# A change to a kernel

A Trainium2 kernel in raw Bass. Each change is traced through the code before it is run; then its result is given, and at the end why.

## The inputs

From the reference program:

~~~python
kernel_name = 'mk_adj_resnorm_d4_adj_r2_b1f5b5'
~~~

The reference program's inputs, by name, type and shape:

~~~text
x: float32 [128, 128, 128]
adj: float32 [128, 128, 128]
nodemask: float32 [128, 128]
L0_gnn_W: float32 [128, 128]
L0_gnn_bias: float32 [128]
L0_gnn_prelu_a: float32 []
L1_gnn_weight: float32 [128, 128]
L1_gnn_bias: float32 [128]
L2_gnn_weight: float32 [5, 128, 128]
L2_gnn_w_ih: float32 [384, 128]
L2_gnn_w_hh: float32 [384, 128]
L2_gnn_b_ih: float32 [384]
L2_gnn_b_hh: float32 [384]
L3_gnn_W1: float32 [5, 128, 256]
L3_gnn_b1: float32 [5, 256]
L3_gnn_W2: float32 [5, 256, 128]
L3_gnn_b2: float32 [5, 128]
L3_gnn_fusion_w: float32 [5]
~~~

## The kernel

This version passes the check below. Parts that the changes do not touch are left out, as marked.

~~~python
from contextlib import ExitStack
import concourse.bass as bass
from concourse import mybir
ALU = mybir.AluOpType
ACT = mybir.ActivationFunctionType
F32 = mybir.dt.float32
F32R = mybir.dt.float32r
F16 = mybir.dt.float16
AX_X = mybir.AxisListType.X
P = 128
EPS = 1e-5
RUNS = [[(0, 25)], [(0, 9)], [(0, 1), (9, 6)], [(6, 3), (12, 3)], [(3, 3), (9, 3)]]
SIZES = [sum(n for _, n in runs) for runs in RUNS]
OFFS = [sum(SIZES[:g]) for g in range(len(SIZES))]
SLOTS = sum(SIZES)
NODES = SIZES[0]
NG = len(RUNS)
SQ = [n * n for n in SIZES]
SQ_OFFS = [sum(SQ[:g]) for g in range(NG)]
def graph_stack_kernel(nc, x, adj, nodemask, w0, bias0, prelu_a, w1, bias1, gw, w_ih, w_hh,
                       b_ih, b_hh, l3_w1, l3_b1, l3_w2, l3_b2, fusion_w, out):
    B, N, D = x.shape
    L = gw.shape[0]
    G4 = 4
    STEPS_A = B // G4
    ITERS = B // (2 * G4)
    GC = 16
    STEPS_C = B // GC
    PAIRS = GC // 2
    GATE = 3 * D
    HC = l3_w1.shape[2] // P
    CS = GC * SLOTS
    SMALL = 6 + NG + NG * HC
    assert N == P and D == P
    an_dram = nc.dram_tensor("an_dram", (B, sum(SQ)), F32, kind="Internal").ap()
    adj_nm = adj.rearrange("s n m -> n s m")
    x_nm = x.rearrange("s n d -> n s d")
    out_nm = out.rearrange("s n d -> n s d")
    ctx = ExitStack()
    with ctx:
        def sem(name):
            return ctx.enter_context(nc.semaphore(name))
        def sb(name, shape, dt=F32, scope=ctx):
            return scope.enter_context(nc.sbuf_tensor(name, shape, dt))
        x2 = sb("x2", [P, B * D])
        ident = sb("ident", [P, P])
        w0_sb = sb("w0_sb", [P, D])
        w1_sb = sb("w1_sb", [P, D])
        bias0_bc = sb("bias0_bc", [P, D])
        bias1_bc = sb("bias1_bc", [P, D])
        alpha = sb("alpha", [P, 1])
        smallT = sb("smallT", [P, SMALL])
        bih, bhh = smallT[:, 0:3], smallT[:, 3:6]
        b2T, b1T = smallT[:, 6:6 + NG], smallT[:, 6 + NG:SMALL]
        nbz = sb("nbz", [P, 1])
        brz = sb("brz", [P, 2])
        maskT = sb("maskT", [P, B])
        half = sb("half", [P, GC])
        eps = sb("eps", [P, GC])
        wx_hi = sb("wx_hi", [P, L * GATE], F32R)
        wx_lo = sb("wx_lo", [P, L * GATE], F32R)
        wh_hi = sb("wh_hi", [P, GATE], F32R)
        wh_lo = sb("wh_lo", [P, GATE], F32R)
        v1 = sb("v1", [P, NG * HC * P])
        v2 = sb("v2", [P, NG * HC * P])
        nw = sb("nw", [P, NG])
        nwb2 = sb("nwb2", [P, NG])
        anT = sb("anT", [P, sum(SQ)])
        psum = ctx.enter_context(nc.psum_tensor("psum", [P, 8 * 512], F32))
        bank = [psum[:, i * 512:(i + 1) * 512] for i in range(8)]
        sa = ExitStack()
        sc_raw = sb("wraw", [P, (2 * 3 + L) * P], scope=sa)
        wT = sb("wT", [P, (3 + L) * P], scope=sa)
        mask_sb = sb("mask_sb", [P, P], scope=sa)
        small = sb("small", [SMALL, P], scope=sa)
        fw = sb("fw", [P, NG], scope=sa)
        fmx = sb("fmx", [P, 1], scope=sa)
        fsum = sb("fsum", [P, 1], scope=sa)
        adj25 = sb("adj25", [P, NODES * NODES], scope=sa)
        cmp_a = sb("cmp_a", [P, sum(SQ)], scope=sa)
        deg = sb("deg", [P, SLOTS], scope=sa)
        deg0 = sb("deg0", [P, SLOTS], scope=sa)
        dinv = sb("dinv", [P, SLOTS], scope=sa)
        half53 = sb("half53", [P, SLOTS], scope=sa)
        ADJ = [sb(f"adj{i}", [P, G4 * N], scope=sa) for i in range(4)]
        X0 = [sb(f"x0_{i}", [P, G4 * D], scope=sa) for i in range(4)]
        ADJT = [sb(f"adjT{i}", [P, G4 * N], scope=sa) for i in range(4)]
        X1 = [sb(f"x1_{i}", [P, G4 * D], scope=sa) for i in range(4)]
        YT0 = sb("yT0", [P, G4 * N], scope=sa)
        YT1 = sb("yT1", [P, G4 * N], scope=sa)
        U = sb("u", [P, G4 * D], scope=sa)
        V = sb("v", [P, G4 * D], scope=sa)
        WS0 = [sb(f"ws0_{i}", [P, G4 * D], scope=sa) for i in range(2)]
        WS1 = [sb(f"ws1_{i}", [P, G4 * D], scope=sa) for i in range(2)]
        X1B = [sb(f"x1b{i}", [P, G4 * D], scope=sa) for i in range(2)]
        ST0, ST1 = (sb(f"st{i}", [P, G4 * 6], scope=sa) for i in range(2))
        MV0 = [sb(f"mv0_{i}", [P, G4 * 2], scope=sa) for i in range(2)]
        MV1 = [sb(f"mv1_{i}", [P, G4 * 2], scope=sa) for i in range(2)]
        VE0, VE1 = (sb(f"ve{i}", [P, G4], scope=sa) for i in range(2))
        RS0 = [sb(f"rs0_{i}", [P, G4], scope=sa) for i in range(2)]
        RS1 = [sb(f"rs1_{i}", [P, G4], scope=sa) for i in range(2)]
        sa.close()
# ... lines 103 to 105 left out
        ADJR = [sb(f"adjr{s}", [P, G4 * N], scope=sbb) for s in range(2)]
        A16 = [sb(f"a16_{s}", [P, G4 * N], F16, scope=sbb) for s in range(2)]
        X2S = [sb(f"x2s{s}", [P, G4 * D], scope=sbb) for s in range(2)]
        HT = [sb(f"ht{s}", [P, G4 * N], scope=sbb) for s in range(2)]
        HT_HI = [sb(f"hth{s}", [P, G4 * N], F32R, scope=sbb) for s in range(2)]
        HT_LO = [sb(f"htl{s}", [P, G4 * N], F32R, scope=sbb) for s in range(2)]
        PT_HI = [sb(f"pth{s}", [P, G4 * N], F32R, scope=sbb) for s in range(2)]
        PT_LO = [sb(f"ptl{s}", [P, G4 * N], F32R, scope=sbb) for s in range(2)]
        HN_HI = [sb(f"hnh{s}", [P, G4 * D], F16, scope=sbb) for s in range(2)]
        HN_LO = [sb(f"hnl{s}", [P, G4 * D], F16, scope=sbb) for s in range(2)]
        RT = [sb(f"rt{s}", [P, G4 * N], scope=sbb) for s in range(2)]
        ZW = [sb(f"zw{s}", [P, G4 * N], scope=sbb) for s in range(2)]
        ZH = [sb(f"zh{s}", [P, G4 * N], scope=sbb) for s in range(2)]
        WB = [sb(f"wb{s}", [P, G4 * N], scope=sbb) for s in range(2)]
        YB = [sb(f"yb{s}", [P, G4 * D], scope=sbb) for s in range(2)]
        STB = [sb(f"stb{s}", [P, G4 * 6], scope=sbb) for s in range(2)]
        MVB = [sb(f"mvb{s}", [P, G4 * 2], scope=sbb) for s in range(2)]
        VEB = [sb(f"veb{s}", [P, G4], scope=sbb) for s in range(2)]
        RSB = [sb(f"rsb{s}", [P, G4], scope=sbb) for s in range(2)]
        sbb.close()
        X3S = sb("x3s", [P, PAIRS * D])
        SP_T = sb("sp_t", [P, CS])
        HID = [sb(f"hid{c}", [P, CS]) for c in range(HC)]
        TT = sb("tt", [P, CS])
        TN = sb("tn", [P, PAIRS * P])
        OT = sb("ot", [P, CS])
        YO = sb("yo", [P, 2 * GC * D])
        STC = sb("stc", [P, GC * 6])
        MVC = sb("mvc", [P, 2 * GC * 2])
        VEC = sb("vec", [P, GC])
        RSC = sb("rsc", [P, 2 * GC])
        NMC = sb("nmc", [P, 2 * GC])
# ... lines 138 to 140 left out
        w_ld_misc = sem("w_ld_misc")
        w_ident = sem("w_ident")
        w_consts = sem("w_consts")
# ... lines 144 to 150 left out
        w_pow = sem("w_pow")
        an_st = sem("an_st")
        n2_zero = sem("n2_zero")
        l3_ld = sem("l3_ld")
        a_ld = [sem(f"a_ld{i}") for i in range(4)]
        a_tadj = sem("a_tadj")
        a_adjT = sem("a_adjT")
        a_y0, a_yT0, a_z0 = sem("a_y0"), sem("a_yT0"), sem("a_z0")
        a_y1, a_yT1, a_z1 = sem("a_y1"), sem("a_yT1"), sem("a_z1")
        a_u, a_m, a_v, a_w0 = sem("a_u"), sem("a_m"), sem("a_v"), sem("a_w0")
        a_w1 = sem("a_w1")
        a_bs0, a_mv0, a_ve0, a_rs0 = sem("a_bs0"), sem("a_mv0"), sem("a_ve0"), sem("a_rs0")
        a_bs1, a_mv1, a_ve1, a_rs1 = sem("a_bs1"), sem("a_mv1"), sem("a_ve1"), sem("a_rs1")
        a_x1, a_x1b, a_x2 = sem("a_x1"), sem("a_x1b"), sem("a_x2")
        def sem2(name):
            return [sem(f"{name}{s}") for s in range(2)]
        b_ldx, b_lda, b_a16 = sem2("b_ldx"), sem2("b_lda"), sem2("b_a16")
        b_t0, b_h0 = sem2("b_t0"), sem2("b_h0")
        b_hnh, b_hnl, b_hth, b_htl = sem2("b_hnh"), sem2("b_hnl"), sem2("b_hth"), sem2("b_htl")
# ... lines 170 to 186 left out
        def steps_a(role):
            last_lag = 4
            total = STEPS_A + last_lag
            def peeled(k):
                role(k, k % 4, lambda lag: 0 <= k - lag < STEPS_A)
            return peeled, total
        def run_a(eng, role):
            peeled, total = steps_a(role)
            for k in range(4):
                peeled(k)
            with eng.Fori(1, STEPS_A // 4) as j:
                for m in range(4):
                    role(j * 4 + m, m, lambda lag: True)
            for k in range(STEPS_A, total):
                peeled(k)
        items = [(s, l) for l in range(L) for s in range(2)]
        def run_b(eng, half_step):
            def item(i, it):
                n = len(items)
                at = it + i // n
                if isinstance(at, int) and not 0 <= at < ITERS:
                    return None
                return (*items[i % n], at)
            def half(j, it):
                second = item(j, it)
                tails = [t if t and t[1] == L - 1 else None for t in (item(j - 1, it), item(j - 2, it), item(j - 3, it))]
                after = item(j + 2, it) if second and second[1] == L - 1 else None
                half_step(item(j + 1, it), second, tails, after)
            def body(it):
                for j in range(len(items)):
                    half(j, it)
# ... lines 218 to 224 left out
        def run_c(eng, step):
            for k in range(4):
                step(k, k % 2, lambda lag: k - lag >= 0)
            with eng.Fori(2, STEPS_C // 2) as j:
                for m in range(2):
                    step(j * 2 + m, m, lambda lag: True)
            for k in range(STEPS_C, STEPS_C + 3):
                step(k, k % 2, lambda lag: k - lag < STEPS_C)
        def wait_apart(eng, signal, value):
            eng.wait_ge(w_ident, 2)
            eng.wait_ge(signal, value)
        def slots(t, g):
            return t.rearrange("p (s c) -> p s c", c=SLOTS)[:, :, OFFS[g]:OFFS[g] + SIZES[g]]
        def slots2(lo, g):
            two = psum[:, lo * 512:(lo + 2) * 512].rearrange("p (b x) -> p b x", b=2)[:, :, 0:GC // 2 * SLOTS]
            return two.rearrange("p b (s c) -> p b s c", c=SLOTS)[:, :, :, OFFS[g]:OFFS[g] + SIZES[g]]
        def by_group(lo, g):
            c = GC * (OFFS[g] - NODES) if g else 0
            return bank[lo + (g > 0)][:, c:c + GC * SIZES[g]]
        def grp(t, g):
            return t[:, GC * OFFS[g]:GC * (OFFS[g] + SIZES[g])]
        def per_graph(ap, g):
            return ap.rearrange("p (s n) -> p s n", n=SIZES[g])
        def cols(t, i):
            return t[:, i * P:(i + 1) * P]
        def bc4(t):
            return t[:, :].unsqueeze(1).to_broadcast([P, G4, D])
        def v4(t):
            return t.rearrange("p (s d) -> p s d", s=G4)
        @block.sync
        def _(sp):
# ... lines 256 to 259 left out
            sp.dma_start(sc_raw[:, 6 * P:(6 + L) * P].rearrange("p (g d) -> p g d", g=L),
                         gw.rearrange("l p d -> p l d")).then_inc(w_ld_tr, 16)
            sp.dma_start(mask_sb[:, :], nodemask).then_inc(w_ld_tr, 16)
            sp.dma_start(small[0:3, :], b_ih.rearrange("(g p) -> g p", p=P)).then_inc(w_ld_tr, 16)
            sp.dma_start(small[3:6, :], b_hh.rearrange("(g p) -> g p", p=P)).then_inc(w_ld_tr, 16)
            sp.dma_start(small[6:6 + NG, :], l3_b2).then_inc(w_ld_tr, 16)
            sp.dma_start(small[6 + NG:SMALL, :], l3_b1.rearrange("g (c p) -> (g c) p", p=P)).then_inc(w_ld_tr, 16)
            sp.dma_start(w0_sb[:, :], w0).then_inc(w_ld_misc, 16)
            sp.dma_start(w1_sb[:, :], w1).then_inc(w_ld_misc, 16)
            sp.dma_start(bias0_bc[:, :], bias0.partition_broadcast(P)).then_inc(w_ld_misc, 16)
            sp.dma_start(bias1_bc[:, :], bias1.partition_broadcast(P)).then_inc(w_ld_misc, 16)
            sp.dma_start(alpha[:, :], prelu_a.partition_broadcast(P)).then_inc(w_ld_misc, 16)
            def load_a(k, m, has):
                if not has(0):
                    return
                if not (isinstance(k, int) and k < 4):
                    sp.wait_ge(a_w0, k - 3)
                sp.dma_start(v4(ADJ[m][:, :]), adj_nm[:, bass.ds(k * G4, G4), :]).then_inc(a_ld[m], 16)
                sp.dma_start(v4(X0[m][:, :]), x_nm[:, bass.ds(k * G4, G4), :]).then_inc(a_ld[m], 16)
            for k in range(4):
                load_a(k, k, lambda lag: True)
            sp.dma_start(adj25[:, :].rearrange("s (i j) -> s i j", i=NODES),
                         adj[:, 0:NODES, 0:NODES]).then_inc(w_ld_a25, 16)
            sp.dma_start(fw[:, :], fusion_w.partition_broadcast(P)).then_inc(w_ld_fw, 16)
            sp.dma_start(v1[:, :].rearrange("p (g e) -> p g e", g=NG),
                         l3_w1.rearrange("g p e -> p g e")).then_inc(w_ld_misc, 16)
            sp.dma_start(v2[:, :].rearrange("p (g c d) -> p g c d", g=NG, c=HC),
                         l3_w2.rearrange("g (c p) d -> p g c d", p=P)).then_inc(w_ld_misc, 16)
            with sp.Fori(1, STEPS_A // 4) as j:
                for m in range(4):
                    load_a(j * 4 + m, m, lambda lag: True)
            def load_b(s, it):
                if not (isinstance(it, int) and it == 0):
                    sp.wait_ge(b_t0[s], it)
                    sp.wait_ge(b_hnl[s], L * it - (L - 1))
                    sp.wait_ge(b_a16[s], it)
                q = it * 2 + s
                sp.dma_start(X2S[s][:, :], x2[:, bass.ds(q * G4 * D, G4 * D)]).then_inc(b_ldx[s], 16)
                sp.dma_start(v4(ADJR[s][:, :]), adj_nm[:, bass.ds(q * G4, G4), :]).then_inc(b_lda[s], 16)
            sp.wait_ge(w_v, W_AN)
            sp.dma_start(an_dram, anT[:, :]).then_inc(an_st, 16)
            sp.wait_ge(a_x2, STEPS_A)
            for s in range(2):
                load_b(s, 0)
# ... lines 304 to 344 left out
        @block.gpsimd
        def _(pool):
            nc.gpsimd.memset(ident[:, :], 0.0).then_inc(w_ident, 1)
            pool.wait_ge(w_ident, 1)
            nc.gpsimd.affine_select(out=ident[:, :], in_=ident[:, :], compare_op=ALU.not_equal, fill=1.0,
                                    base=0, pattern=[[-1, P]], channel_multiplier=1).then_inc(w_ident, 1)
            nc.gpsimd.memset(half[:, :], -0.5).then_inc(w_consts, 1)
            nc.gpsimd.memset(half53[:, :], -0.5).then_inc(w_consts, 1)
            nc.gpsimd.memset(eps[:, :], EPS).then_inc(w_consts, 1)
            pool.wait_ge(w_consts, 3)
            pool.wait_ge(w_v, W_DEG)
            nc.gpsimd.tensor_tensor(dinv[:, :], deg[:, :], half53[:, :], ALU.pow).then_inc(w_pow, 1)
            def rstd(mv, ve, rs, n, s_mv, at, s_ve, s_rs):
                pool.wait_ge(s_mv, at)
                nc.gpsimd.tensor_tensor(ve[:, :], mv.rearrange("p (s t) -> p s t", t=2)[:, :, 1],
                                        eps[:, 0:n], ALU.add).then_inc(s_ve, 1)
                pool.wait_ge(s_ve, at)
                nc.gpsimd.tensor_tensor(rs, ve[:, :], half[:, 0:n], ALU.pow).then_inc(s_rs, 1)
            def step_a(k, m, has):
                if has(2):
                    pool.wait_ge(a_x1, k - 1)
                    nc.gpsimd.tensor_tensor(v4(X1B[m % 2][:, :]), v4(X1[(m - 2) % 4][:, :]),
                                            bc4(bias1_bc), ALU.add).then_inc(a_x1b, 1)
                if has(1):
                    rstd(MV0[(m - 1) % 2][:, :], VE0, RS0[(m - 1) % 2][:, :], G4, a_mv0, k, a_ve0, a_rs0)
                if has(3):
                    rstd(MV1[(m - 3) % 2][:, :], VE1, RS1[(m - 3) % 2][:, :], G4, a_mv1, k - 2, a_ve1, a_rs1)
            pool.wait_ge(w_ld_misc, 16 * 7)
            run_a(pool, step_a)
            pool.wait_ge(a_x2, STEPS_A)
            for h in range(2):
                w = B // 2 * SLOTS
                nc.gpsimd.memset(n2[:, h * w:(h + 1) * w], 0.0).then_inc(n2_zero, 1)
                nc.gpsimd.memset(m2[:, h * w:(h + 1) * w], 0.0).then_inc(n2_zero, 1)
            def half_b(first, second, tails, after):
                if first:
                    s, l, it = first
                    n1 = it * L + l + 1
                    pool.wait_ge(b_hth[s], n1)
                    if l == 0:
                        pool.wait_ge(b_h0[s], it + 1)
                    nc.gpsimd.tensor_tensor(HT_LO[s][:, :], HT[s][:, :], HT_HI[s][:, :].bitcast(F32),
                                            ALU.subtract).then_inc(b_htl[s], 1)
                if second:
                    s, l, it = second
                    n1 = it * L + l + 1
                    pool.wait_ge(b_z[s], n1)
                    nc.gpsimd.tensor_tensor(ZH[s][:, :], ZW[s][:, :], HT[s][:, :], ALU.mult)\
                      .then_inc(b_zh[s], 1)
                if tails[0]:
                    s, l, it = tails[0]
                    q = it * 2 + s
                    wait_apart(pool, b_ye[s], it + 1)
                    nc.gpsimd.tensor_tensor(v4(YB[s][:, :]), v4(YB[s][:, :]),
                                            maskT[:, bass.ds(q * G4, G4)].unsqueeze(2).to_broadcast([P, G4, D]),
                                            ALU.mult).then_inc(b_ym[s], 1)
                    wait_apart(pool, b_ym[s], it + 1)
                    nc.gpsimd.tensor_tensor(YB[s][:, :], YB[s][:, :], x2[:, bass.ds(q * G4 * D, G4 * D)],
                                            ALU.add).then_inc(b_y[s], 1)
                if tails[1]:
                    s, l, it = tails[1]
                    rstd(MVB[s][:, :], VEB[s], RSB[s][:, :], G4, b_mv[s], it + 1, b_ve[s], b_rs[s])
            run_b(pool, half_b)
            def step_c(k, m, has):
                if has(2) and has(4):
                    pool.wait_ge(c_yoh, 2 * (k - 3))
                if has(2):
                    rstd(MVC[:, m * GC * 2:(m + 1) * GC * 2], VEC, RSC[:, m * GC:(m + 1) * GC], GC,
                         c_mv, k - 1, c_ve, c_rs)
            run_c(pool, step_c)
        @block.scalar
        def _(act):
            act.wait_ge(w_tr, 1)
            nc.scalar.activation(maskT[:, :], bank[5][:, 0:P], ACT.Copy).then_inc(w_ev, 1)
            nc.scalar.activation(wT[:, 0:3 * P], bank[6][:, 0:3 * P], ACT.Copy).then_inc(w_ev, 1)
            nc.scalar.activation(wT[:, 3 * P:7 * P], bank[4][:, :], ACT.Copy).then_inc(w_ev, 1)
            nc.scalar.activation(wT[:, 7 * P:8 * P], bank[5][:, P:2 * P], ACT.Copy).then_inc(w_ev, 1)
            nc.scalar.activation(smallT[:, :], bank[5][:, 2 * P:2 * P + SMALL], ACT.Copy).then_inc(w_ev, 1)
            nc.scalar.activation(wh_hi[:, :], bank[7][:, 0:3 * P], ACT.Copy).then_inc(w_hi, 1)
            for l in range(L):
                act.wait_ge(w_prod, l + 1)
                nc.scalar.activation(wx_hi[:, l * GATE:(l + 1) * GATE], bank[l][:, 0:GATE], ACT.Copy)\
                  .then_inc(w_hi, 1)
            act.wait_ge(w_v, W_FMX)
            nc.scalar.activation(fw[:, :], fw[:, :], ACT.Exp, bias=fmx[:, 0:1], accum_out=fsum[:, 0:1])\
              .then_inc(w_exp, 1)
            def step_a(k, m, has):
                if has(0):
                    act.wait_ge(a_tadj, k + 1)
                    if has(4):
                        act.wait_ge(a_y1, k - 3)
                    nc.scalar.activation(ADJT[m][:, :], bank[0][:, :], ACT.Copy).then_inc(a_adjT, 1)
                if has(2):
                    act.wait_ge(a_y1, k - 1)
                    nc.scalar.activation(YT1[:, :], bank[3][:, :], ACT.Copy).then_inc(a_yT1, 1)
                if has(0):
                    act.wait_ge(a_y0, k + 1)
                    nc.scalar.activation(YT0[:, :], bank[1][:, :], ACT.Copy).then_inc(a_yT0, 1)
            run_a(act, step_a)
            def half_b(first, second, tails, after):
                if second:
                    s, l, it = second
                    n1 = it * L + l + 1
                    act.wait_ge(b_R[s], n1)
                    nc.scalar.activation(RT[s][:, :], bank[4 * s + 0][:, :], ACT.Sigmoid,
                                         bias=brz[:, 0:1]).then_inc(b_r[s], 1)
                if first:
                    s, l, it = first
                    n1 = it * L + l + 1
                    if l == 0:
                        act.wait_ge(b_t0[s], it + 1)
                        nc.scalar.activation(HT_HI[s][:, :], bank[4 * s + 2][:, :], ACT.Copy)\
                          .then_inc(b_hth[s], 1)
                        act.wait_ge(b_ldx[s], 16 * it + 16)
                        nc.scalar.activation(HN_HI[s][:, :], X2S[s][:, :], ACT.Copy).then_inc(b_hnh[s], 1)
                    else:
                        act.wait_ge(b_h[s], n1 - 1)
                        nc.scalar.activation(HT_HI[s][:, :], HT[s][:, :], ACT.Copy).then_inc(b_hth[s], 1)
                if tails[0]:
                    s, l, it = tails[0]
                    act.wait_ge(b_tp[s], it * L + L)
                    nc.scalar.activation(YB[s][:, :], bank[4 * s + 3][:, :], ACT.Copy).then_inc(b_ye[s], 1)
                if first:
                    s, l, it = first
                    n1 = it * L + l + 1
                    if l > 0:
                        act.wait_ge(b_tp[s], n1 - 1)
                        nc.scalar.activation(HN_HI[s][:, :], bank[4 * s + 3][:, :], ACT.Copy)\
                          .then_inc(b_hnh[s], 1)
                if second:
                    s, l, it = second
                    n1 = it * L + l + 1
                    act.wait_ge(b_Z[s], n1)
                    nc.scalar.activation(ZW[s][:, :], bank[4 * s + 1][:, :], ACT.Sigmoid,
                                         bias=brz[:, 1:2]).then_inc(b_z[s], 1)
                    nc.scalar.activation(WB[s][:, :], bank[4 * s + 1][:, :], ACT.Sigmoid,
                                         bias=nbz[:, 0:1], scale=-1.0).then_inc(b_w[s], 1)
                    act.wait_ge(b_t2[s], n1)
                    nc.scalar.activation(RT[s][:, :], RT[s][:, :], ACT.Tanh, bias=bih[:, 2:3])\
                      .then_inc(b_n[s], 1)
                if first:
                    s, l, it = first
                    n1 = it * L + l + 1
                    act.wait_ge(b_at[s], n1)
                    nc.scalar.activation(PT_HI[s][:, :], bank[4 * s + 3][:, :], ACT.Copy)\
                      .then_inc(b_ph[s], 1)
            act.wait_ge(w_v, W_BRZ)
            act.wait_ge(a_x2, STEPS_A)
            run_b(act, half_b)
            def apply_c(k, m, some):
                h = (m + 1) % 2
                for i in some:
                    c = h * GC + i
                    last = nc.scalar.activation(YO[:, c * D:(c + 1) * D],
                                                x2[:, bass.ds(((k - 3) * GC + i) * D, D)],
                                                ACT.Identity, bias=NMC[:, c:c + 1], scale=RSC[:, c:c + 1])
                last.then_inc(c_yoh, 1)
            def step_c(k, m, has):
                if has(1):
                    act.wait_ge(c_n, k)
                    nc.scalar.activation(TN[0:2 * SLOTS, :], psum[0:2 * SLOTS, 6 * 512:8 * 512], ACT.Copy)\
                      .then_inc(c_tn, 1)
                if has(0):
                    act.wait_ge(c_s, k + 1)
                    nc.scalar.activation(SP_T[:, :].rearrange("p (b x) -> p b x", b=2),
                                         psum[:, 0:2 * 512].rearrange("p (b x) -> p b x", b=2)[:, :, 0:CS // 2],
                                         ACT.Copy).then_inc(c_st, 1)
                if has(1):
                    act.wait_ge(c_o, k)
                    for g in range(NG):
                        nc.scalar.activation(slots(OT[:, :], g).rearrange("p (b s) c -> p b s c", b=2),
                                             slots2(6, g), ACT.Relu,
                                             bias=nwb2[:, g:g + 1], scale=nw[:, g:g + 1]).then_inc(c_ro, 1)
                if has(3):
                    wait_apart(act, c_nm, k - 2)
                    if has(5):
                        wait_apart(act, c_out[(m + 1) % 2], (k - 3 - (m + 1) % 2) * 8)
                    apply_c(k, m, range(GC // 2))
                if has(0):
                    act.wait_ge(c_h[0], k + 1)
                    for g in range(NG):
                        nc.scalar.activation(grp(HID[0], g), by_group(2, g), ACT.Relu,
# ... lines 527 to 532 left out
            for s in range(2):
                act.wait_ge(b_x3[s], ITERS)
            run_c(act, step_c)
        @block.vector
        def _(dve):
            def norm(tile, st, mv, n, s_in, at, s_bs, s_mv):
                wait_apart(dve, s_in, at)
                for i in range(n):
                    last = nc.vector.bn_stats(st[:, 6 * i:6 * i + 6], tile[:, i * D:(i + 1) * D])
                last.then_inc(s_bs, 1)
                wait_apart(dve, s_bs, at)
                for i in range(n):
                    last = nc.vector.bn_aggr(mv[:, 2 * i:2 * i + 2], st[:, 6 * i:6 * i + 6])
                last.then_inc(s_mv, 1)
            def apply(dst, tile, mv, rs, n, s_rs, at, s_out):
                dve.wait_ge(s_rs, at)
                for i in range(n):
                    last = nc.vector.tensor_scalar(dst(i), tile[:, i * D:(i + 1) * D], mv[:, 2 * i:2 * i + 1],
                                                   rs[:, i:i + 1], ALU.subtract, ALU.mult)
                last.then_inc(s_out, 1)
            dve.wait_ge(w_hi, 1)
            nc.vector.tensor_tensor(wh_lo[:, :], bank[7][:, 0:3 * P], wh_hi[:, :].bitcast(F32),
# ... lines 555 to 560 left out
            count = [0]
            def link(ins):
                count[0] += 1
                ins.then_inc(w_v, 1)
                dve.wait_ge(w_v, count[0])
# ... lines 566 to 602 left out
            for g in range(NG):
                d = dinv[:, OFFS[g]:OFFS[g] + SIZES[g]]
                last = nc.vector.tensor_tensor(an[g], an[g],
                                               d.unsqueeze(2).to_broadcast([P, SIZES[g], SIZES[g]]), ALU.mult)
            link(last)
            dve.wait_ge(w_exp, 1)
            link(nc.vector.reciprocal(fsum[:, :], fsum[:, :]))
            link(nc.vector.tensor_scalar(nw[:, :], fw[:, :], fsum[:, 0:1], None, ALU.mult))
            link(nc.vector.tensor_tensor(nwb2[:, :], nw[:, :], b2T[:, :], ALU.mult))
            assert count[0] == W_ALL
            dve.wait_ge(w_ld_misc, 16 * 7)
            def step_a(k, m, has):
                if has(2):
                    p = m % 2
                    apply(lambda i: cols(X1[(m - 2) % 4], i), WS0[p], MV0[p], RS0[p], G4, a_rs0, k - 1, a_x1)
                if has(4):
                    p = m % 2
                    apply(lambda i: x2[:, bass.ds(((k - 4) * G4 + i) * D, D)], WS1[p], MV1[p], RS1[p], G4,
                          a_rs1, k - 3, a_x2)
                if has(1):
                    p = (m - 1) % 2
                    dve.wait_ge(a_z0, k)
                    nc.vector.tensor_tensor(v4(U[:, :]), v4(bank[2][:, :]), bc4(bias0_bc), ALU.add)\
                      .then_inc(a_u, 1)
                    dve.wait_ge(a_u, k)
                    nc.vector.tensor_scalar(V[:, :], U[:, :], 0.0, alpha[:, 0:1], ALU.min, ALU.mult)\
                      .then_inc(a_m, 1)
                    dve.wait_ge(a_m, k)
                    nc.vector.scalar_tensor_tensor(V[:, :], U[:, :], 0.0, V[:, :], ALU.max, ALU.add)\
                      .then_inc(a_v, 1)
                    dve.wait_ge(a_v, k)
                    nc.vector.tensor_tensor(WS0[p][:, :], V[:, :], X0[(m - 1) % 4][:, :], ALU.add)\
                      .then_inc(a_w0, 1)
                    norm(WS0[p], ST0, MV0[p], G4, a_w0, k, a_bs0, a_mv0)
                if has(3):
                    p = (m - 3) % 2
                    dve.wait_ge(a_z1, k - 2)
                    dve.wait_ge(a_x1b, k - 2)
                    nc.vector.tensor_tensor(WS1[p][:, :], bank[4][:, :], X1B[p][:, :], ALU.add)\
                      .then_inc(a_w1, 1)
                    norm(WS1[p], ST1, MV1[p], G4, a_w1, k - 2, a_bs1, a_mv1)
            run_a(dve, step_a)
            def half_b(first, second, tails, after):
                if second:
                    s, l, it = second
                    n1 = it * L + l + 1
                    dve.wait_ge(b_r[s], n1)
                    nc.vector.scalar_tensor_tensor(RT[s][:, :], bank[4 * s + 2][:, :], bhh[:, 2:3],
                                                   RT[s][:, :], ALU.add, ALU.mult).then_inc(b_t1[s], 1)
                if second:
                    s, l, it = second
                    n1 = it * L + l + 1
                    dve.wait_ge(b_t1[s], n1)
                    dve.wait_ge(b_I[s], n1)
                    nc.vector.tensor_tensor(RT[s][:, :], bank[4 * s + 3][:, :], RT[s][:, :], ALU.add)\
                      .then_inc(b_t2[s], 1)
                if first:
                    s, l, it = first
                    n1 = it * L + l + 1
                    if l == 0:
                        dve.wait_ge(b_hth[s], n1)
                        nc.vector.tensor_copy(HT[s][:, :], bank[4 * s + 2][:, :]).then_inc(b_h0[s], 1)
                        dve.wait_ge(b_lda[s], 16 * it + 16)
                        nc.vector.tensor_scalar(A16[s][:, :], ADJR[s][:, :], 0.0, None, ALU.not_equal)\
                          .then_inc(b_a16[s], 1)
                        dve.wait_ge(b_hnh[s], n1)
                        nc.vector.tensor_tensor(HN_LO[s][:, :], X2S[s][:, :], HN_HI[s][:, :], ALU.subtract)\
                          .then_inc(b_hnl[s], 1)
                    else:
                        dve.wait_ge(b_hnh[s], n1)
                        nc.vector.tensor_tensor(HN_LO[s][:, :], bank[4 * s + 3][:, :], HN_HI[s][:, :],
                                                ALU.subtract).then_inc(b_hnl[s], 1)
                if tails[1]:
                    s, l, it = tails[1]
                    norm(YB[s], STB[s], MVB[s], G4, b_y[s], it + 1, b_bs[s], b_mv[s])
                if tails[2]:
                    s, l, it = tails[2]
                    q = it * 2 + s
                    apply(lambda i: x2[:, bass.ds((q * G4 + i) * D, D)], YB[s], MVB[s], RSB[s], G4,
                          b_rs[s], it + 1, b_x3[s])
                if second:
                    s, l, it = second
                    n1 = it * L + l + 1
                    dve.wait_ge(b_n[s], n1)
                    dve.wait_ge(b_w[s], n1)
                    nc.vector.tensor_tensor(RT[s][:, :], RT[s][:, :], WB[s][:, :], ALU.mult)\
                      .then_inc(b_q[s], 1)
                if first:
                    s, l, it = first
                    n1 = it * L + l + 1
                    dve.wait_ge(b_ph[s], n1)
                    nc.vector.tensor_tensor(PT_LO[s][:, :], bank[4 * s + 3][:, :],
                                            PT_HI[s][:, :].bitcast(F32), ALU.subtract).then_inc(b_pl[s], 1)
                if second:
                    s, l, it = second
                    n1 = it * L + l + 1
                    dve.wait_ge(b_q[s], n1)
                    dve.wait_ge(b_zh[s], n1)
                    nc.vector.tensor_tensor(HT[s][:, :], RT[s][:, :], ZH[s][:, :], ALU.add)\
                      .then_inc(b_h[s], 1)
            run_b(dve, half_b)
            def step_c(k, m, has):
# ... lines 705 to 721 left out
                if has(1):
# ... lines 723 to 725 left out
                    for g in range(1, NG):
                        at = OFFS[g]
                        for n0, cnt in RUNS[g]:
                            if done:
                                dve.wait_ge(c_add, (k - 1) * ADDS + done)
                            nc.vector.tensor_tensor(ov[:, :, n0:n0 + cnt], ov[:, :, n0:n0 + cnt],
                                                    ov[:, :, at:at + cnt], ALU.add).then_inc(c_add, 1)
                            at += cnt
                            done += 1
# ... lines 735 to 752 left out
        def _(pe):
# ... lines 754 to 761 left out
            for l in range(L):
                dst = bank[4][:, l * P:(l + 1) * P] if l < 4 else bank[5][:, P:2 * P]
                last = nc.tensor.transpose(dst, cols(sc_raw, 6 + l), ident[:, :])
            last.then_inc(w_tr, 1)
            pe.wait_ge(w_ev, 5)
            for l in range(L):
                mm(bank[l][:, 0:GATE], cols(wT, 3 + l), wT[:, 0:GATE], start=True, stop=True)\
                    .then_inc(w_prod, 1)
            pe.wait_ge(w_lo, L + 1)
            pe.wait_ge(w_ld_misc, 16 * 7)
            def four(dst, lhs, rhs, signal):
                for i in range(G4):
                    last = mm(cols(dst, i), lhs(i), rhs(i), start=True, stop=True)
                last.then_inc(signal, 1)
            def step_a(k, m, has):
                if has(0):
                    pe.wait_ge(a_ld[m], (k - m) * 8 + 32)
                    if has(1):
                        pe.wait_ge(a_adjT, k)
                    for i in range(G4):
                        last = nc.tensor.transpose(cols(bank[0], i), cols(ADJ[m], i), ident[:, :])
                    last.then_inc(a_tadj, 1)
                if has(2):
                    pe.wait_ge(a_x1, k - 1)
                    mp = (m - 2) % 4
                    four(bank[3], lambda i: cols(X1[mp], i), lambda i: cols(ADJT[mp], i), a_y1)
                if has(0):
                    pe.wait_ge(a_adjT, k + 1)
                    four(bank[1], lambda i: cols(X0[m], i), lambda i: cols(ADJT[m], i), a_y0)
                if has(2):
                    pe.wait_ge(a_yT1, k - 1)
                    if has(3):
                        pe.wait_ge(a_w1, k - 2)
                    four(bank[4], lambda i: cols(YT1, i), lambda i: w1_sb[:, :], a_z1)
                if has(0):
                    pe.wait_ge(a_yT0, k + 1)
                    if has(1):
                        pe.wait_ge(a_u, k)
                    four(bank[2], lambda i: cols(YT0, i), lambda i: w0_sb[:, :], a_z0)
            run_a(pe, step_a)
            def hi_passes(dst, w_h, w_l, col, h, start):
                mm(dst[:, :], w_h[:, col:col + P], h[:, :], start=start, stop=False)
                mm(dst[:, :], w_l[:, col:col + P], h[:, :], start=False, stop=False)
            def lo_pass(dst, w_h, col, lo, stop):
                return mm(dst[:, :], w_h[:, col:col + P], lo[:, :], start=False, stop=stop)
            def start(s, it):
                pe.wait_ge(b_ldx[s], 16 * it + 16)
                if not (isinstance(it, int) and it == 0):
                    pe.wait_ge(b_t1[s], it * L)
                for i in range(G4):
                    last = nc.tensor.transpose(cols(bank[4 * s + 2], i), cols(X2S[s], i), ident[:, :])
                last.then_inc(b_t0[s], 1)
            def half_b(first, second, tails, after):
                if first and not second:
                    start(first[0], first[2])
                if second:
                    s, l, it = second
                    g = l * GATE
                    hi_passes(bank[4 * s + 3], wx_hi, wx_lo, g + 2 * P, PT_HI[s], True)
                    lo_pass(bank[4 * s + 3], wx_hi, g + 2 * P, PT_LO[s], True).then_inc(b_I[s], 1)
                    lo_pass(bank[4 * s + 1], wx_hi, g + P, PT_LO[s], True).then_inc(b_Z[s], 1)
                if first:
                    s, l, it = first
                    n1 = it * L + l + 1
                    pe.wait_ge(b_hth[s], n1)
                    if l == 0:
                        pe.wait_ge(b_h0[s], it + 1)
                    for b in range(3):
                        hi_passes(bank[4 * s + b], wh_hi, wh_lo, b * P, HT_HI[s], True)
                    if l == 0:
                        pe.wait_ge(b_a16[s], it + 1)
                    pe.wait_ge(b_hnl[s], n1)
                    if l == 0 and not (isinstance(it, int) and it == 0):
                        pe.wait_ge(b_ye[s], it)
                    for i in range(G4):
                        mm(cols(bank[4 * s + 3], i), cols(HN_HI[s], i), cols(A16[s], i), start=True, stop=False)
                        last = mm(cols(bank[4 * s + 3], i), cols(HN_LO[s], i), cols(A16[s], i),
                                  start=False, stop=True)
                    last.then_inc(b_at[s], 1)
                    pe.wait_ge(b_htl[s], n1)
                    for b in range(3):
                        lo_pass(bank[4 * s + b], wh_hi, b * P, HT_LO[s], b == 2)
                    pe.wait_ge(b_ph[s], n1)
                    for b in range(2):
                        hi_passes(bank[4 * s + b], wx_hi, wx_lo, l * GATE + b * P, PT_HI[s], False)
                    pe.wait_ge(b_pl[s], n1)
                    lo_pass(bank[4 * s + 0], wx_hi, l * GATE, PT_LO[s], True).then_inc(b_R[s], 1)
                if after:
                    start(after[0], after[2])
                if second:
                    s, l, it = second
                    n1 = it * L + l + 1
                    pe.wait_ge(b_h[s], n1)
                    for i in range(G4):
                        last = nc.tensor.transpose(cols(bank[4 * s + 3], i), cols(HT[s], i), ident[:, :])
                    last.then_inc(b_tp[s], 1)
            pe.wait_ge(a_x2, STEPS_A)
            run_b(pe, half_b)
            W2 = 2 * SLOTS
# ... lines 861 to 898 left out
                        for c in range(HC):
                            pe.wait_ge(c_rh[c], NG * k + g + 1)
                            last = mm(by_group(0, g), v2[:, (g * HC + c) * P:(g * HC + c + 1) * P],
                                      grp(HID[c], g), start=c == 0, stop=c == HC - 1)
                    last.then_inc(c_t, 1)
            pe.wait_ge(l3_ld, 16 * L3_LOADS)
            for s in range(2):
                pe.wait_ge(b_x3[s], ITERS)
            run_c(pe, step_c)
W_BRZ, W_FMX, W_DEG, W_AN, W_ALL = 2, 4, 9, 13, 16
ADDS = sum(len(r) for r in RUNS[1:])
L3_LOADS = 2 * sum(len(r) for r in RUNS) + 2 * NG
_INS = ['x', 'adj', 'nodemask', 'L0_gnn_W', 'L0_gnn_bias', 'L0_gnn_prelu_a', 'L1_gnn_weight', 'L1_gnn_bias',
        'L2_gnn_weight', 'L2_gnn_w_ih', 'L2_gnn_w_hh', 'L2_gnn_b_ih', 'L2_gnn_b_hh', 'L3_gnn_W1', 'L3_gnn_b1',
        'L3_gnn_W2', 'L3_gnn_b2', 'L3_gnn_fusion_w']
def kernel(**inputs):
    import numpy as _np
    import concourse.bacc as _bacc
    from concourse import mybir as _mybir
    from concourse.bass_utils import run_bass_kernel_spmd as _run
    nc = _bacc.Bacc("TRN2", target_bir_lowering=False, num_devices=1)
    arrays, args = {}, []
    for name in _INS:
# ... lines 922 to 925 left out
        args.append(nc.dram_tensor(f"in_{name}_dram", a.shape, _mybir.dt.from_np(a.dtype), kind="ExternalInput").ap())
    shape = tuple(inputs['x'].shape)
    args.append(nc.dram_tensor("out_0_dram", shape, _mybir.dt.float32, kind="ExternalOutput").ap())
# ... lines 929 to 932 left out
~~~

## The check

Each version is built for the chip and then run in the instruction-level simulator with its race detector on. The run must end, and the outputs must be finite and agree with the reference within bounds. A version can fail by a data race, a semaphore race, a deadlock, NaN or inf, wrong values, a read of memory that it has not written, or a refusal by the build. The simulator fills memory that was never written with NaN and refuses most reads of bytes that still belong to an earlier tile.

## Change 1, to the kernel above

~~~diff
--- before.py
+++ after.py
@@ -44,11 +44,6 @@
             return scope.enter_context(nc.sbuf_tensor(name, shape, dt))
         x2 = sb("x2", [P, B * D])
         ident = sb("ident", [P, P])
-        w0_sb = sb("w0_sb", [P, D])
-        w1_sb = sb("w1_sb", [P, D])
-        bias0_bc = sb("bias0_bc", [P, D])
-        bias1_bc = sb("bias1_bc", [P, D])
-        alpha = sb("alpha", [P, 1])
         smallT = sb("smallT", [P, SMALL])
         bih, bhh = smallT[:, 0:3], smallT[:, 3:6]
         b2T, b1T = smallT[:, 6:6 + NG], smallT[:, 6 + NG:SMALL]
@@ -69,6 +64,13 @@
         psum = ctx.enter_context(nc.psum_tensor("psum", [P, 8 * 512], F32))
         bank = [psum[:, i * 512:(i + 1) * 512] for i in range(8)]
         sa = ExitStack()
+        w0_sb = sb("w0_sb", [P, D], scope=sa)
+        w1_sb = sb("w1_sb", [P, D], scope=sa)
+        bias0_row = sb("bias0_row", [1, G4 * D], scope=sa)
+        ones_row = sb("ones_row", [1, P], scope=sa)
+        beta = sb("beta", [P, 1], scope=sa)
+        bias1_bc = sb("bias1_bc", [P, D], scope=sa)
+        alpha = sb("alpha", [P, 1], scope=sa)
         sc_raw = sb("wraw", [P, (2 * 3 + L) * P], scope=sa)
         wT = sb("wT", [P, (3 + L) * P], scope=sa)
         mask_sb = sb("mask_sb", [P, P], scope=sa)
@@ -88,8 +90,10 @@
         X1 = [sb(f"x1_{i}", [P, G4 * D], scope=sa) for i in range(4)]
         YT0 = sb("yT0", [P, G4 * N], scope=sa)
         YT1 = sb("yT1", [P, G4 * N], scope=sa)
-        U = sb("u", [P, G4 * D], scope=sa)
+        RL = sb("rl", [P, G4 * D], scope=sa)
         V = sb("v", [P, G4 * D], scope=sa)
+        NM0 = [sb(f"nm0_{i}", [P, G4], scope=sa) for i in range(2)]
+        NM1 = [sb(f"nm1_{i}", [P, G4], scope=sa) for i in range(2)]
         WS0 = [sb(f"ws0_{i}", [P, G4 * D], scope=sa) for i in range(2)]
         WS1 = [sb(f"ws1_{i}", [P, G4 * D], scope=sa) for i in range(2)]
         X1B = [sb(f"x1b{i}", [P, G4 * D], scope=sa) for i in range(2)]
@@ -157,7 +161,8 @@
         a_adjT = sem("a_adjT")
         a_y0, a_yT0, a_z0 = sem("a_y0"), sem("a_yT0"), sem("a_z0")
         a_y1, a_yT1, a_z1 = sem("a_y1"), sem("a_yT1"), sem("a_z1")
-        a_u, a_m, a_v, a_w0 = sem("a_u"), sem("a_m"), sem("a_v"), sem("a_w0")
+        a_rl, a_v, a_w0 = sem("a_rl"), sem("a_v"), sem("a_w0")
+        a_nm0, a_nm1 = sem("a_nm0"), sem("a_nm1")
         a_w1 = sem("a_w1")
         a_bs0, a_mv0, a_ve0, a_rs0 = sem("a_bs0"), sem("a_mv0"), sem("a_ve0"), sem("a_rs0")
         a_bs1, a_mv1, a_ve1, a_rs1 = sem("a_bs1"), sem("a_mv1"), sem("a_ve1"), sem("a_rs1")
@@ -266,7 +271,8 @@
             sp.dma_start(small[6 + NG:SMALL, :], l3_b1.rearrange("g (c p) -> (g c) p", p=P)).then_inc(w_ld_tr, 16)
             sp.dma_start(w0_sb[:, :], w0).then_inc(w_ld_misc, 16)
             sp.dma_start(w1_sb[:, :], w1).then_inc(w_ld_misc, 16)
-            sp.dma_start(bias0_bc[:, :], bias0.partition_broadcast(P)).then_inc(w_ld_misc, 16)
+            for i in range(G4):
+                sp.dma_start(cols(bias0_row, i), bias0.rearrange("(a d) -> a d", a=1)).then_inc(w_ld_misc, 16)
             sp.dma_start(bias1_bc[:, :], bias1.partition_broadcast(P)).then_inc(w_ld_misc, 16)
             sp.dma_start(alpha[:, :], prelu_a.partition_broadcast(P)).then_inc(w_ld_misc, 16)
             def load_a(k, m, has):
@@ -351,7 +357,8 @@
             nc.gpsimd.memset(half[:, :], -0.5).then_inc(w_consts, 1)
             nc.gpsimd.memset(half53[:, :], -0.5).then_inc(w_consts, 1)
             nc.gpsimd.memset(eps[:, :], EPS).then_inc(w_consts, 1)
-            pool.wait_ge(w_consts, 3)
+            nc.gpsimd.memset(ones_row[:, :], 1.0).then_inc(w_consts, 1)
+            pool.wait_ge(w_consts, 4)
             pool.wait_ge(w_v, W_DEG)
             nc.gpsimd.tensor_tensor(dinv[:, :], deg[:, :], half53[:, :], ALU.pow).then_inc(w_pow, 1)
             def rstd(mv, ve, rs, n, s_mv, at, s_ve, s_rs):
@@ -365,11 +372,11 @@
                     pool.wait_ge(a_x1, k - 1)
                     nc.gpsimd.tensor_tensor(v4(X1B[m % 2][:, :]), v4(X1[(m - 2) % 4][:, :]),
                                             bc4(bias1_bc), ALU.add).then_inc(a_x1b, 1)
-                if has(1):
-                    rstd(MV0[(m - 1) % 2][:, :], VE0, RS0[(m - 1) % 2][:, :], G4, a_mv0, k, a_ve0, a_rs0)
                 if has(3):
                     rstd(MV1[(m - 3) % 2][:, :], VE1, RS1[(m - 3) % 2][:, :], G4, a_mv1, k - 2, a_ve1, a_rs1)
-            pool.wait_ge(w_ld_misc, 16 * 7)
+                if has(1):
+                    rstd(MV0[(m - 1) % 2][:, :], VE0, RS0[(m - 1) % 2][:, :], G4, a_mv0, k, a_ve0, a_rs0)
+            pool.wait_ge(w_ld_misc, 16 * W_MISC)
             run_a(pool, step_a)
             pool.wait_ge(a_x2, STEPS_A)
             for h in range(2):
@@ -428,18 +435,34 @@
             act.wait_ge(w_v, W_FMX)
             nc.scalar.activation(fw[:, :], fw[:, :], ACT.Exp, bias=fmx[:, 0:1], accum_out=fsum[:, 0:1])\
               .then_inc(w_exp, 1)
+            def apply(dst, tile, nm, rs, s_nm, at, s_out):
+                wait_apart(act, s_nm, at)
+                for i in range(G4):
+                    last = nc.scalar.activation(dst(i), cols(tile, i), ACT.Identity, bias=nm[:, i:i + 1],
+                                                scale=rs[:, i:i + 1])
+                last.then_inc(s_out, 1)
             def step_a(k, m, has):
+                if has(2):
+                    p = m % 2
+                    apply(lambda i: cols(X1[(m - 2) % 4], i), WS0[p], NM0[p], RS0[p], a_nm0, k - 1, a_x1)
                 if has(0):
                     act.wait_ge(a_tadj, k + 1)
                     if has(4):
                         act.wait_ge(a_y1, k - 3)
                     nc.scalar.activation(ADJT[m][:, :], bank[0][:, :], ACT.Copy).then_inc(a_adjT, 1)
+                if has(1):
+                    act.wait_ge(a_z0, k)
+                    nc.scalar.activation(RL[:, :], bank[2][:, :], ACT.Relu).then_inc(a_rl, 1)
                 if has(2):
                     act.wait_ge(a_y1, k - 1)
                     nc.scalar.activation(YT1[:, :], bank[3][:, :], ACT.Copy).then_inc(a_yT1, 1)
                 if has(0):
                     act.wait_ge(a_y0, k + 1)
                     nc.scalar.activation(YT0[:, :], bank[1][:, :], ACT.Copy).then_inc(a_yT0, 1)
+                if has(4):
+                    p = m % 2
+                    apply(lambda i: x2[:, bass.ds(((k - 4) * G4 + i) * D, D)], WS1[p], NM1[p], RS1[p],
+                          a_nm1, k - 3, a_x2)
             run_a(act, step_a)
             def half_b(first, second, tails, after):
                 if second:
@@ -609,38 +632,52 @@
             link(nc.vector.reciprocal(fsum[:, :], fsum[:, :]))
             link(nc.vector.tensor_scalar(nw[:, :], fw[:, :], fsum[:, 0:1], None, ALU.mult))
             link(nc.vector.tensor_tensor(nwb2[:, :], nw[:, :], b2T[:, :], ALU.mult))
+            dve.wait_ge(w_ld_misc, 16 * W_MISC)
+            link(nc.vector.tensor_scalar(beta[:, :], alpha[:, :], -1.0, 1.0, ALU.mult, ALU.add))
             assert count[0] == W_ALL
-            dve.wait_ge(w_ld_misc, 16 * 7)
+            dve.wait_ge(w_ld_misc, 16 * W_MISC)
+            def stats(tile, st, s_in, at, s_bs):
+                wait_apart(dve, s_in, at)
+                for i in range(G4):
+                    last = nc.vector.bn_stats(st[:, 6 * i:6 * i + 6], cols(tile, i))
+                last.then_inc(s_bs, 1)
+            def aggregate(st, mv, s_bs, at, s_mv):
+                wait_apart(dve, s_bs, at)
+                for i in range(G4):
+                    last = nc.vector.bn_aggr(mv[:, 2 * i:2 * i + 2], st[:, 6 * i:6 * i + 6])
+                last.then_inc(s_mv, 1)
+            def neg_mean(nm, mv, rs, s_rs, at, s_nm):
+                dve.wait_ge(s_rs, at)
+                nc.vector.scalar_tensor_tensor(nm[:, :], mv[:, 0:2 * G4:2], -1.0, rs[:, :], ALU.mult, ALU.mult)\
+                  .then_inc(s_nm, 1)
             def step_a(k, m, has):
-                if has(2):
-                    p = m % 2
-                    apply(lambda i: cols(X1[(m - 2) % 4], i), WS0[p], MV0[p], RS0[p], G4, a_rs0, k - 1, a_x1)
-                if has(4):
-                    p = m % 2
-                    apply(lambda i: x2[:, bass.ds(((k - 4) * G4 + i) * D, D)], WS1[p], MV1[p], RS1[p], G4,
-                          a_rs1, k - 3, a_x2)
-                if has(1):
-                    p = (m - 1) % 2
+                p0, p1 = (m - 1) % 2, (m - 3) % 2
+                if has(1):
                     dve.wait_ge(a_z0, k)
-                    nc.vector.tensor_tensor(v4(U[:, :]), v4(bank[2][:, :]), bc4(bias0_bc), ALU.add)\
-                      .then_inc(a_u, 1)
-                    dve.wait_ge(a_u, k)
-                    nc.vector.tensor_scalar(V[:, :], U[:, :], 0.0, alpha[:, 0:1], ALU.min, ALU.mult)\
-                      .then_inc(a_m, 1)
-                    dve.wait_ge(a_m, k)
-                    nc.vector.scalar_tensor_tensor(V[:, :], U[:, :], 0.0, V[:, :], ALU.max, ALU.add)\
-                      .then_inc(a_v, 1)
-                    dve.wait_ge(a_v, k)
-                    nc.vector.tensor_tensor(WS0[p][:, :], V[:, :], X0[(m - 1) % 4][:, :], ALU.add)\
-                      .then_inc(a_w0, 1)
-                    norm(WS0[p], ST0, MV0[p], G4, a_w0, k, a_bs0, a_mv0)
+                    dve.wait_ge(a_rl, k)
+                    nc.vector.scalar_tensor_tensor(V[:, :], bank[2][:, :], alpha[:, 0:1], X0[(m - 1) % 4][:, :],
+                                                   ALU.mult, ALU.add).then_inc(a_v, 1)
                 if has(3):
-                    p = (m - 3) % 2
                     dve.wait_ge(a_z1, k - 2)
                     dve.wait_ge(a_x1b, k - 2)
-                    nc.vector.tensor_tensor(WS1[p][:, :], bank[4][:, :], X1B[p][:, :], ALU.add)\
+                    nc.vector.tensor_tensor(WS1[p1][:, :], bank[4][:, :], X1B[p1][:, :], ALU.add)\
                       .then_inc(a_w1, 1)
-                    norm(WS1[p], ST1, MV1[p], G4, a_w1, k - 2, a_bs1, a_mv1)
+                if has(1):
+                    dve.wait_ge(a_v, k)
+                    nc.vector.scalar_tensor_tensor(WS0[p0][:, :], RL[:, :], beta[:, 0:1], V[:, :],
+                                                   ALU.mult, ALU.add).then_inc(a_w0, 1)
+                if has(3):
+                    stats(WS1[p1], ST1, a_w1, k - 2, a_bs1)
+                if has(1):
+                    stats(WS0[p0], ST0, a_w0, k, a_bs0)
+                if has(3):
+                    aggregate(ST1, MV1[p1], a_bs1, k - 2, a_mv1)
+                if has(1):
+                    aggregate(ST0, MV0[p0], a_bs0, k, a_mv0)
+                if has(3):
+                    neg_mean(NM1[p1], MV1[p1], RS1[p1], a_rs1, k - 2, a_nm1)
+                if has(1):
+                    neg_mean(NM0[p0], MV0[p0], RS0[p0], a_rs0, k, a_nm0)
             run_a(dve, step_a)
             def half_b(first, second, tails, after):
                 if second:
@@ -768,7 +805,8 @@
                 mm(bank[l][:, 0:GATE], cols(wT, 3 + l), wT[:, 0:GATE], start=True, stop=True)\
                     .then_inc(w_prod, 1)
             pe.wait_ge(w_lo, L + 1)
-            pe.wait_ge(w_ld_misc, 16 * 7)
+            pe.wait_ge(w_consts, 4)
+            pe.wait_ge(w_ld_misc, 16 * W_MISC)
             def four(dst, lhs, rhs, signal):
                 for i in range(G4):
                     last = mm(cols(dst, i), lhs(i), rhs(i), start=True, stop=True)
@@ -796,8 +834,11 @@
                 if has(0):
                     pe.wait_ge(a_yT0, k + 1)
                     if has(1):
-                        pe.wait_ge(a_u, k)
-                    four(bank[2], lambda i: cols(YT0, i), lambda i: w0_sb[:, :], a_z0)
+                        pe.wait_ge(a_v, k)
+                    mm(bank[2][:, :], ones_row[0:1, :], bias0_row[0:1, :], start=True, stop=False)
+                    for i in range(G4):
+                        last = mm(cols(bank[2], i), cols(YT0, i), w0_sb[:, :], start=False, stop=i == G4 - 1)
+                    last.then_inc(a_z0, 1)
             run_a(pe, step_a)
             def hi_passes(dst, w_h, w_l, col, h, start):
                 mm(dst[:, :], w_h[:, col:col + P], h[:, :], start=start, stop=False)
@@ -905,8 +946,9 @@
             for s in range(2):
                 pe.wait_ge(b_x3[s], ITERS)
             run_c(pe, step_c)
-W_BRZ, W_FMX, W_DEG, W_AN, W_ALL = 2, 4, 9, 13, 16
+W_BRZ, W_FMX, W_DEG, W_AN, W_ALL = 2, 4, 9, 13, 17
 ADDS = sum(len(r) for r in RUNS[1:])
+W_MISC = 10
 L3_LOADS = 2 * sum(len(r) for r in RUNS) + 2 * NG
 _INS = ['x', 'adj', 'nodemask', 'L0_gnn_W', 'L0_gnn_bias', 'L0_gnn_prelu_a', 'L1_gnn_weight', 'L1_gnn_bias',
         'L2_gnn_weight', 'L2_gnn_w_ih', 'L2_gnn_w_hh', 'L2_gnn_b_ih', 'L2_gnn_b_hh', 'L3_gnn_W1', 'L3_gnn_b1',
~~~

### Trace

**1. Hunks in order.**
- `w0_sb`, `w1_sb`, `bias1_bc` and `alpha` move to scope `sa`. `bias0_bc` becomes `bias0_row` [1,512], and `ones_row` and `beta` are new.
- `U` becomes `RL`; `NM0` and `NM1` are added (two slots each). Semaphores `a_u`, `a_m` go; `a_rl`, `a_nm0`, `a_nm1` come.
- Four DMAs fill `bias0_row`. Pool sets `ones_row`, its rstd calls swap order, and its wait becomes `W_MISC`.
- ACT takes both normalisation applies (to `X1` and `x2`) and the relu of bank 2.
- DVE gets `beta`, and `step_a` is split into stats, aggregate and neg_mean.
- PE adds the bias through a K=1 matmul in bank 2 and waits on `a_v`. `W_ALL` becomes 17 and `W_MISC` 10.

**2. Counts.** `w_ld_misc` had w0, w1, bias0, bias1, alpha, v1 and v2, which is 7. Bias0 becomes four loads, so 10, matching `W_MISC = 10`. `beta` adds one link, giving 17. `w_consts` gets four increments and both waits name 4. Whether an omitted line waits on another value cannot be seen.

**3. Arithmetic.** Before: max(z,0) + alpha·min(z,0) + x. Now V = alpha·z + x and WS0 = (1−alpha)·relu(z) + V, which is the same number. `beta` = alpha·(−1)+1. NM = −mean·rstd, and Identity(rstd·w + NM) is the normalisation. `mv[:, 0:2 * G4:2]` selects the four means. Values agree.

**4. Bank 2 accumulation.** `mm(bank[2][:, :], ones_row..., start=True, stop=False)` writes all 512 columns on 128 partitions; the four later matmuls use start=False and add. The Trainium skill states that a first_mm matmul clears the bank's bits and sets those it writes, so the adds land on the bias. Size is 512 fp32, one bank. `ones_row` is covered by `pe.wait_ge(w_consts, 4)`, the row by the `W_MISC` wait.

**5. Bank 2 readers.** ACT reads it for `RL` and DVE for `V`. `dve.wait_ge(a_rl, k)` separates them, and `pe.wait_ge(a_v, k)` holds the next write behind both. Closed.

**6. RL reuse.** ACT overwrites `RL` at step k; DVE read it at step k−1 before `a_w0` = k−1. ACT's apply at step k first waits `a_nm0` ≥ k−1, which follows that read through mv0 and rs0. That apply exists wherever a previous RL does (k ≥ 2, and k = STEPS_A). Ordered.

**7. WS0, NM0, RS0.** DVE step k writes batch k−1; ACT read the slot's batch k−3 under `a_x1` = k−2. PE waits `a_x1` ≥ k−2 in step k−1 before issuing the z0 that DVE step k awaits. Pool waits `a_x1` ≥ k−1 before its `RS0` write. Ordered, also at k = STEPS_A.

**8. X1 slots.** ACT at step k writes batch k−2 over batch k−6. `a_nm0` ≥ k−1 comes from DVE step k−1, which waited `a_x1b` ≥ k−3, and ACT itself waited `a_y1` ≥ k−2 a step earlier. The readers of batch k−6 are long finished.

**9. Deadlock.** DVE step k needs `a_rl` k from ACT step k, which needs `a_nm0` k−1 from DVE step k−1 and `a_tadj` k+1 from the start of PE step k. DVE's `a_rs1` k−2 needs Pool step k, which needs `a_x1` k−1 from the start of ACT step k. No cycle appears.

**10. WS1 reuse, the question.** The apply to x2 used to read `WS1` on DVE, the engine that writes it. Now ACT reads it, at the end of ACT step k for batch k−4, and signals `a_x2`. Nobody in the printed `step_a` roles waits on `a_x2`. DVE at step k writes batch k−3 into the slot that held batch k−5, read at the end of ACT step k−1. What orders them?

**11. Middle trip, k = 9.** DVE writes batch 6 in slot 0; ACT read batch 4 there at the end of its step 8. Before the write DVE waited `a_rl` ≥ 9 (under has(1)). That increment is ACT's relu of step 9, behind the step-8 apply on ACT's queue, which the Trainium skill calls strict FIFO. The ordering rests on the has(1) branch. First reuse, k = 5, is the same.

**12. Tail, k = S+1 with S = STEPS_A (a multiple of 4).** has(1) is k−1 = S < S, false, so there is no `a_rl` wait. has(3) is true: batch S−2, m = 1, `p1 = (m - 3) % 2` = 0. DVE waits only `a_z1` ≥ S−1 and `a_x1b` ≥ S−1, then writes `WS1[0]`.
- `a_z1` = S−1 comes from PE step S, which waits `a_yT1` ≥ S−1, incremented by ACT's `YT1` copy in step S, plus `a_x1` ≥ S−1 and `a_w1` ≥ S−2.
- `a_x1b` = S−1 comes from Pool step S, behind `a_x1` ≥ S−1, ACT's first work in step S.
- DVE's own step S ended on `a_rs0` ≥ S, whose chain reaches ACT only as far as the relu of step S.

ACT step S, in order: apply to X1, relu, `YT1` copy, then has(4): apply with p = m % 2 = 0, reading `WS1[0]` for batch S−4. Every signal DVE could have seen comes from before that apply. Its own gate, `a_nm1` ≥ S−3, orders it after old data and not before the new write.

So DVE's `WS1[p1]` write and ACT's four reads of `WS1[0]` are unordered. In time ACT probably wins, since the z1 matmuls lie between, but nothing enforces it.

**13. k = S+2.** Batch S−1, slot 1; ACT reads batch S−3 at the end of step S+1, again after the `YT1` copy that releases the chain. The same gap. `NM1` and `RS1` are safe: Pool step S+1 waits `a_x1` ≥ S, from ACT step S+1, after the step-S apply.

**14. Phase B over `sa`.** PE, ACT, Pool and SP wait `a_x2` ≥ S. DVE's first phase-B write follows `b_hth`, issued by ACT after that wait. Overlaid buffers are covered.

**15. Weighing.** Build legality, counts, arithmetic and liveness show no fault. One fault stands: in the drained steps the `WS1` overwrite by DVE has no order against ACT's apply. It exists on every schedule as a missing edge, so the race detector should report it; values would likely be right. The forecast is a data race on `WS1`, with some doubt about how strictly the detector judges an unexercised overlap.

Verdict before the run: it fails with a data race (chance of passing: 17 in 100).

### Result

The version failed with a data race.

~~~text
RaceCondition: Single-core race (core 0)
WRITE(ws1_0) without proper synchronization with prior op READ(ws1_0) which is Activation instruction #376, but this WRITE is only synchronized with Activation instructions through #375.
Prior Instruction I-1034 : ACT Activation wait:S[a_nm1]>=29 out=[dt.float32@x2_set+14336:[[16384, 128], [1, 128]]] in=[dt.float32@ws1_0_set:[[512, 128], [1, 128]], dt.float32@nm1_0_set:[[4, 128], [1, 1]], dt.float32@rs1_0_set:[[4, 128], [1, 1]], 0] func=ActivationFunctionType.Identity 
Current Instruction I-2373 : DVE TensorTensor wait:S[a_x1b]>=31 out=[dt.float32@ws1_0_set:[[512, 128], [1, 512]]] in=[dt.float32@psum_set+2048:[[4096, 128], [1, 512]], dt.float32@x1b0_set:[[512, 128], [1, 512]]] op=AluOpType.add  update:S[a_w1]++1
~~~

## Trying a fix

Steps 12 and 13. ACT's `a_nm1` >= 29 is k = 32; DVE's `a_x1b` >= 31 is k = 33, so STEPS_A is 32. `WS1[0]` needs `a_x2` >= k - 4 before reuse. Waiting there also orders k = 34's `RS1` and `NM1` writes, which step 13's `a_x1` does not.

~~~diff
--- before.py
+++ after.py
@@ -661,4 +661,6 @@
                     dve.wait_ge(a_z1, k - 2)
                     dve.wait_ge(a_x1b, k - 2)
+                    if has(5):
+                        dve.wait_ge(a_x2, k - 4)
                     nc.vector.tensor_tensor(WS1[p1][:, :], bank[4][:, :], X1B[p1][:, :], ALU.add)\
                       .then_inc(a_w1, 1)
~~~

Batch k - 5 is read in ACT step k - 1, whose increment makes `a_x2` k - 4. The wait holds at k = 33 and 34, and is 0 at k = 4 inside the loop. That ACT step needs `a_nm1` k - 4 from DVE step k - 2, so no cycle forms. All increments come from one engine. The remaining risk is a fault in later phases or in left-out lines that this race hid. Chance of passing: 86 in 100.

The patched version passed the check.

The run confirms that the `WS1` race is gone and that no other fault shows; it was not run on a chip. It does not prove the `RS1` and `NM1` part alone. The patch cures the fault. Inside the loop the wait adds no order, since `a_rl` already gives it. In the drain it gives up any overlap of DVE's `WS1` add with ACT's previous apply. The wait could also stand only where `has(1)` is false.

## Why change 1 failed

A reader on another engine has to be followed by a wait before its buffer is overwritten. In the kernel before the change, the apply ran on DVE, and before the overwrite DVE waited on `a_w1`, an increment of its own that came after the apply. The rule comes from the code and the message; the Trainium skill adds that engines synchronise only through semaphores. A chip lacks this order too, so DVE could overwrite columns that ACT has not read (not run).

The trace in hindsight. The forecast was right, by the real cause, which step 12 found. Step 13 is false in part: "`NM1` and `RS1` are safe". Its reason covers k = S+1 only. At k = S+2 Pool's `has(2)` is false, so Pool waits just `a_mv1` ≥ S, which DVE reaches without the apply of ACT's step S+1; slot 1 of `RS1` and `NM1` had the same gap. Step 15's "One fault stands", which names `WS1` alone, is too narrow for that reason. In the patched version it is closed, because the wait `a_x2` ≥ S−2 precedes DVE's stats and so both writes. Step 12's "ACT probably wins" was a guess that no run tests. The result settles the doubt about the detector's strictness. The `WS1` gap at S+2 was not named by the message, and the patch closes it too.

To carry over. When a buffer's reader moves to another engine in a pipelined loop, run the drain steps by hand: a wait that ordered reuse in the steady state may sit under a `has(...)` branch that is false there.
